# A change to a kernel

A Trainium2 kernel in raw Bass. Each change is traced through the code before it is run; then its result is given, and at the end why.

## The inputs

From the reference program:

~~~python
kernel_name = 'mk_seq_postln_d1_jaxref_r8_eb6085'
_drawn_inputs = setup_inputs
def setup_inputs(seed: int=0):
    np.random.seed(seed)
    _w = jnp.asarray
    def _L0_attn_setup():
        import jax, jax.numpy as jnp
        import numpy as np
        MAX_DIST = 8
        GUIDANCE_WEIGHT = 0.4
        EPS_MAG = 1e-06
        EPS_COS = 1e-08
        EPS_WSUM = 1e-08
        key = jax.random.key(seed)
        k1, k2 = jax.random.split(key)
        embeddings = jax.random.normal(k1, (4, 256, 128), dtype=jnp.float32)
        guidance_trajectories = jax.random.normal(k2, (64, 128), dtype=jnp.float32)
        return {'embeddings': embeddings, 'guidance_trajectories': guidance_trajectories}
    _L0_attn_in = _L0_attn_setup()
    def _L0_ffn_setup():
        import jax, jax.numpy as jnp
        import numpy as np
        B, S, D, F, E = (4, 256, 128, 512, 8)
        LN_EPS = 1e-05
        key = jax.random.key(seed)
        ks = jax.random.split(key, 6)
        sc = 0.02
        return {'x': jax.random.normal(ks[0], (B, S, D), dtype=jnp.float32), 'Wr': jax.random.normal(ks[1], (D, E), dtype=jnp.float32) * sc, 'br': jnp.zeros((E,), jnp.float32), 'ln_g': jnp.ones((D,), jnp.float32), 'ln_b': jnp.zeros((D,), jnp.float32), 'W1': jax.random.normal(ks[2], (E, D, F), dtype=jnp.float32) * sc, 'b1': jnp.zeros((E, F), jnp.float32), 'W2': jax.random.normal(ks[3], (E, F, D), dtype=jnp.float32) * sc, 'b2': jnp.zeros((E, D), jnp.float32)}
    _L0_ffn_in = _L0_ffn_setup()
    _d = {'L0_attn_embeddings': _L0_attn_in['embeddings'], 'L0_attn_guidance_trajectories': _L0_attn_in['guidance_trajectories'], 'L0_ffn_Wr': _L0_ffn_in['Wr'], 'L0_ffn_br': _L0_ffn_in['br'], 'L0_ffn_ln_g': _L0_ffn_in['ln_g'], 'L0_ffn_ln_b': _L0_ffn_in['ln_b'], 'L0_ffn_W1': _L0_ffn_in['W1'], 'L0_ffn_b1': _L0_ffn_in['b1'], 'L0_ffn_W2': _L0_ffn_in['W2'], 'L0_ffn_b2': _L0_ffn_in['b2']}
    _x0 = _d['L0_attn_embeddings']
    _d['L0_attn_embeddings'] = jax.random.normal(jax.random.fold_in(jax.random.key(seed), 1), (16, 256, 128), dtype=_x0.dtype)
    del _x0
    return _d
def setup_inputs(seed=0):
    import zlib
    import numpy as np
    out = dict(_drawn_inputs(seed))
    spreads = {'L0_ffn_br': (0.0, 0.376),
     'L0_ffn_ln_g': (1.0, 0.6),
     'L0_ffn_ln_b': (0.0, 0.8),
     'L0_ffn_b1': (0.0, 0.8),
     'L0_ffn_b2': (0.0, 0.463)}
    factors = {'L0_ffn_Wr': 2.717, 'L0_ffn_W1': 4.831, 'L0_ffn_W2': 3.854}
    for name, (base, spread) in spreads.items():
        noise = np.random.default_rng([zlib.crc32(name.encode()), seed]).standard_normal(out[name].shape)
        drawn = base * np.exp(spread * noise) if base else spread * noise
        out[name] = jnp.asarray(drawn.astype(out[name].dtype))
    for name, factor in factors.items():
        out[name] = (out[name] * factor).astype(out[name].dtype)
    return out
~~~

## The kernel

This version passes the check below. Parts that the changes do not touch are left out, as marked.

~~~python
from contextlib import ExitStack
import numpy as np
import concourse.bass as bass
from concourse import mybir
F32 = mybir.dt.float32
F16 = mybir.dt.float16
BF16 = mybir.dt.bfloat16
I32 = mybir.dt.int32
ALU = mybir.AluOpType
ACT = mybir.ActivationFunctionType
AX = mybir.AxisListType
P = 128
B, S, D = 16, 256, 128
T = B * S
E, FF = 8, 512
FC = FF // P
G = 64
W = 8
NT = 4
NU = T // (NT * P)
REG = T + P
PADROW = E * REG
# ... lines 23 to 28 stand in the diff
C_BAND = 0
C_ID = C_BAND + 4 * P
C_LT = C_ID + P
# ... lines 32 to 35 left out
C_EID = C_TOK + NU * NT
# ... lines 37 to 56 left out
def build(nc, x, guide, wr, br, ln_g, ln_b, w1, b1, w2, b2, cst, rows, out):
    with ExitStack() as ctx:
        def sb(name, shape, dt=F32):
            return ctx.enter_context(nc.sbuf_tensor(name, shape, dt))
        def sem(name):
            return ctx.enter_context(nc.semaphore(name))
        bank = [ctx.enter_context(nc.psum_tensor(f"bank{i}", [P, 512], F32)) for i in range(8)]
# ... lines 64 to 66 left out
        ones = sb("ones", [P, P])
# ... lines 68 to 76 left out
        gb = sb("gb", [P, 2])
        gbs = sb("gbs", [P, 2])
        W1 = sb("W1", [P, E, FF])
        W2 = sb("W2", [P, E, FC, D])
        W1h = [sb(f"W1h{c}", [P, E, P], F16) for c in range(FC)]
        W1l = [sb(f"W1l{c}", [P, E, P], F16) for c in range(FC)]
        W2h = [sb(f"W2h{c}", [P, E, D], F16) for c in range(FC)]
        W2l = [sb(f"W2l{c}", [P, E, D], F16) for c in range(FC)]
        bias = sb("bias", [96, FF + D])
# ... lines 86 to 93 stand in the diff
        Dd = [sb(f"Dd{i}", [P, 2, 2, D]) for i in range(3)]
        sq = sb("sq", [P, D])
        N = [sb(f"N{i}", [P, NT, D]) for i in range(2)]
# ... lines 97 to 104 left out
        half = sb("minus_half", [P, NT])
        st = [sb(f"st{i}", [P, 12, NT]) for i in range(3)]
        Y = [sb(f"Y{i}", [P, NT, D]) for i in range(2)]
        bn = sb("bn", [P, NT, 6])
        mv = [sb(f"mv{i}", [P, NT, 2]) for i in range(2)]
        R = [sb(f"R{i}", [P, NT, ROW]) for i in range(4)]
# ... lines 111 to 117 left out
        rt = sb("rt", [P, 4, NT])
# ... lines 119 to 128 left out
        blk = sb("blk", [P, 3, NB])
        blk_e = sb("blk_e", [P, 4 * (-(-NB // 4))], I32)
        blk_row = sb("blk_row", [P, 4 * (-(-NB // 4))], I32)
# ... lines 132 to 141 stand in the diff
        hh = [sb(f"hh{i}", [P, FF], F16) for i in range(UN)]
        hl = [sb(f"hl{i}", [P, FF], F16) for i in range(UN)]
        z = [sb(f"z{i}", [P, D]) for i in range(UN)]
        bn2 = [sb(f"bn2{i}", [P, 6]) for i in range(UN)]
# ... lines 146 to 169 stand in the diff
        def pair(b):
# ... lines 171 to 176 stand in the diff
                eng.wait_ge(signal, count)
        def steps(stages):
            hi = max(lead for lead, _ in stages)
            lo = min(lead for lead, _ in stages)
            for b in range(-hi, NB - lo):
                for lead, f in stages:
                    if 0 <= b + lead < NB:
                        f(lambda d, turn=(b + lead) // UN: turn + d, (b + lead) % UN)
        def blocks(turn, k):
            return turn * UN + k + 1
        def pads(eng, first, n):
            at = [eng.alloc_register(f"pad_row{e}") for e in range(n)]
            eng.load(at, pad_row[0:1, first:first + n])
            for e in range(n):
                r = eng.snap(at[e], min_val=0, max_val=PADROW - P)
                eng.dma_start(rows[bass.ds(r, P), :], padt[:, :]).then_inc(padded, 16)
        @block.sync
        def _(sp):
            sp.dma_start(X[:, 0:2, :, :], x[0:2].rearrange("b (p c) d -> p b (c d)", c=2).rearrange(
                "p b (c d) -> p b c d", c=2)).then_inc(ld["x0"], 16)
            nxt = x.rearrange("b s d -> (b s) d")
            nv = nxt[2:T, :].rearrange("(n c) d -> n c d", c=2)[:, 0, :]
            def next_rows(b0, b1, which):
                if b1 < B:
                    sp.dma_start(XN[:, b0:b1, :], nv[b0 * P:b1 * P, :].rearrange("(b p) d -> p b d", p=P)).then_inc(ld[which], 16)
                else:
                    sp.dma_start(XN[:, b0:B - 1, :], nv[b0 * P:(B - 1) * P, :].rearrange("(b p) d -> p b d", p=P)).then_inc(ld[which], 16)
                    sp.dma_start(XN[0:P - 1, B - 1, :], nv[(B - 1) * P:B * P - 1, :]).then_inc(ld[which], 16)
                    sp.dma_start(XN[P - 1:P, B - 1, :], nxt[T - 1:T, :]).then_inc(ld[which], 16)
            next_rows(0, 2, "x0")
            sp.dma_start(C[:, :], cst).then_inc(ld["cst"], 16)
            for n, (a, b) in enumerate(((2, 6), (6, 10), (10, 16)), 1):
                sp.dma_start(X[:, a:b, :, :], x[a:b].rearrange("b (p c) d -> p b c d", c=2)).then_inc(ld[f"x{n}"], 16)
# ... lines 210 to 224 stand in the diff
            pads(sp, 0, E // 2)
            sp.wait_ge(s["table"], 1)
            sp.wait_ge(padded, 16 * (E + 1))
            for i in range(4):
                sp.wait_ge(scattered[i], 16 * NT * (NU // 4))
            held_row = [sp.alloc_register(f"row{i}") for i in range(2 * UN)]
            row = {}
            def load_rows(first):
                n, half = min(UN, NB - first), first // UN % 2 * UN
# ... lines 234 to 248 stand in the diff
        def _(pool):
            pool.memset(bias[:, :], 0.0)
# ... lines 251 to 257 stand in the diff
                pool.memset(R[i][:, :, D + 3:D + 4], 0.0)
            pool.memset(ones[:, :], 1.0)
            pool.memset(ones16[:, :], 1.0)
            pool.memset(gdz[:, D:D + 1], 1.0).then_inc(s["zeroed"], 1)
            pool.wait_ge(s["zeroed"], 1)
            pool.memset(padt[:, D + 2:D + 3].bitcast(I32), T).then_inc(s["pads_ready"], 1)
            def mag_roots(u):
# ... lines 265 to 271 left out
                pool.tensor_tensor(rmag[u % 2][:, :], guarded[:, :], half[:, :], ALU.pow).then_inc(s["rmag"], 1)
            def std_roots(u):
                pool.wait_ge(s["var_in"], u + 1)
                pool.tensor_tensor(rstd[u % 2][:, :], var_in[u % 2][:, 0, :], half[:, :], ALU.pow).then_inc(s["rstd"], 1)
                pool.wait_ge(s["var2_in"], u + 1)
                if u >= 4:
# ... lines 278 to 285 stand in the diff
                    pool.indirect_dma_start(
                        out=rows[:, :], out_offset=bass.IndirectOffsetOnAxis(ap=place[u % 4][:, k:k + 1], axis=0),
                        in_=R[u % 4][:, k, :], in_offset=None).then_inc(scattered[u % 4], 16)
            pool.wait_ge(s["guide_sq"], 1)
            pool.tensor_scalar(gst[:, 1:2], gst[:, 0:1], EPS_COS ** 2, None, ALU.max).then_inc(s["guide_sq"], 1)
            pool.wait_ge(s["guide_sq"], 2)
            pool.tensor_tensor(gst[:, 2:3], gst[:, 1:2], half[0:G, 0:1], ALU.pow).then_inc(s["guide_norm"], 1)
            pool.wait_ge(ld["cst"], 16)
            for i in range(-1, NU + 4):
                if i + 1 < NU:
# ... lines 296 to 318 stand in the diff
            pe.wait_ge(ld["cst"], 16)
            pe.transpose(log_ps[:, 128:128 + G], gdn[:, :], ident[0:G, 0:G]).then_inc(s["guideT_ps"], 1)
            def infl(u):
# ... lines 322 to 325 left out
                    m = pe.matmul(tile_of(infl_ps, k), ET[u % 2][:, k * P:(k + 1) * P], gdz[:, :], start=True, stop=True)
                m.then_inc(s["infl_ps"], 1)
            def xT_(u):
# ... lines 329 to 336 stand in the diff
            def nT_(u):
                pe.wait_ge(s["n"], u + 1)
                if u >= 1:
                    pe.wait_ge(s["nT_sb"], u)
                for k in range(NT):
                    m = pe.transpose(nT_ps[:, k * P:(k + 1) * P], N[u % 2][:, k, :], ident)
# ... lines 343 to 350 left out
                                      start=a == 0, stop=a == 1)
                m.then_inc(s["traj_ps"], 1)
            def logits(u):
# ... lines 354 to 360 stand in the diff
                    m = pe.matmul(log_ps[:, k * E:(k + 1) * E], xT[:, k * P:(k + 1) * P], Wr[:, :], start=True, stop=True)
                m.then_inc(s["logits_ps"], 1)
            def sims(u):
                pe.wait_ge(s["nT_sb"], u + 1)
                if u == 0:
                    pe.wait_ge(s["guideT"], 1)
# ... lines 367 to 369 left out
            def rank(u):
                pe.wait_ge(s["onehot"], u + 1)
                if u >= 1:
                    pe.wait_ge(s["counted"], u)
                pe.matmul(rank_ps, lt16[:, :], oh16[:, :, :], start=True, stop=False)
                pe.matmul(rank_ps, ones16[:, :], carry16[:, :].unsqueeze(1).to_broadcast([P, NT, E]), start=False, stop=False)
                for k in range(1, NT):
# ... lines 377 to 395 stand in the diff
                    rank(i - 3)
                if i < NU:
                    infl(i)
                if 2 <= i <= NU + 1:
                    xT_(i - 2)
            pe.wait_ge(s["counted"], NU)
            pe.matmul(log_ps[:, 300:300 + E], ones16[:, :], carry16[:, :], start=True, stop=True).then_inc(s["tot_ps"], 1)
            pe.wait_ge(s["table"], 1)
            pe.wait_ge(s["split_lo"], 1)
            def b_xT(count, k):
                pe.wait_ge(t["xs"][k], count(1))
                pe.transpose(bank[7 * (k % 2)][:, 0:P], xs[k][:, :], ident).then_inc(every["xT_ps"], 1)
            held_expert = [pe.alloc_register(f"expert{i}") for i in range(2 * UN)]
            expert = {}
            def load_experts(first):
                n, half = min(UN, NB - first), first // UN % 2 * UN
# ... lines 412 to 418 left out
            def b_h(count, k):
# ... lines 420 to 429 left out
                m.then_inc(every["h_ps"], 1)
            def b_y(count, k):
# ... lines 432 to 440 left out
                m.then_inc(every["y_ps"], 1)
            steps([(1, b_h), (4, b_xT), (0, b_next), (0, b_y)])
        @block.scalar
        def _(act):
            act.dma_start(gd[:, :], guide).then_inc(ld["guide"], 16)
            act.wait_ge(s["zeroed"], 1)
            act.activation(warm[:, 0:1], epsc[:, :], ACT.Tanh)
            def sumsq(u):
                act.wait_ge(s["diff"], u + 1)
                for k in range(NT):
                    a = act.activation(sq[:, :], Dd[u % 3][:, k // 2, k % 2, :], ACT.Square, accum_out=sumsq_in[u % 2][:, k:k + 1])
                    act.drain()
                act.nop().then_inc(s["sumsq"], 1)
            def tanh(u):
                act.wait_ge(s["mags"], u + 1)
                act.activation(st[u % 3][:, MT, :], st[u % 3][:, MAG, :], ACT.Tanh, scale=2.0).then_inc(s["tanh"], 1)
            def np_(u):
                act.wait_ge(s["scales"], u + 1)
# ... lines 459 to 462 left out
                act.activation(V[u % 3][:, :, D], st[u % 3][:, MT, :], ACT.Identity).then_inc(s["np"], 1)
            def nT_(u):
# ... lines 465 to 467 left out
                act.activation(nT[:, :], nT_ps[:, :], ACT.Identity).then_inc(s["nT_sb"], 1)
            def et(u):
# ... lines 470 to 472 left out
                act.activation(ET[u % 2][:, :], sims_ps[0:G, :], ACT.Exp, scale=2.0).then_inc(s["ET"], 1)
            def x1(u):
                act.wait_ge(s["x1c"], u + 1)
                if u >= 4:
                    act.wait_ge(scattered[u % 4], 16 * NT * (u // 4))
                for k in range(NT):
                    a = act.activation(R[u % 4][:, k, 0:D], Y[u % 2][:, k, :], ACT.Identity,
                                       scale=rstd[u % 2][:, k:k + 1], bias=st[u % 3][:, WR, k:k + 1])
                a.then_inc(s["x1"], 1)
            def xT_(u):
                act.wait_ge(s["xT_ps"], u + 1)
                if u >= 1:
                    act.wait_ge(s["logits_ps"], u)
                act.activation(xT[:, :], xT_ps[:, :], ACT.Identity).then_inc(s["xT_sb"], 1)
# ... lines 487 to 492 stand in the diff
                act.activation(W2h[c][:, :, :], W2[:, :, c, :], ACT.Identity, scale=scl[:, 2:3]).then_inc(s["split_hi"], 1)
# ... lines 494 to 501 stand in the diff
                    rexp(i - 3)
                if 0 <= i + 1 < NU:
                    tanh(i + 1)
                if 2 <= i <= NU + 1:
                    x1(i - 2)
                if i + 2 < NU:
                    sumsq(i + 2)
                if 2 <= i <= NU + 1:
# ... lines 510 to 518 stand in the diff
            act.wait_ge(s["pad_rows"], 1)
# ... lines 520 to 527 stand in the diff
            def b_xh(count, k):
# ... lines 529 to 541 stand in the diff
            dve.wait_ge(ld["guide"], 16)
            dve.wait_ge(s["zeroed"], 1)
            tt(gdn[:, :], gd[:, :], gd[:, :], ALU.mult)
            ts(gdz[:, 0:D], gd[:, :], GUIDE, None, ALU.mult)
            dve.drain()
            dve.tensor_reduce(gst[:, 0:1], gdn[:, :], AX.X, ALU.add).then_inc(s["guide_sq"], 1)
            def guide():
                dve.wait_ge(s["guide_norm"], 1)
                ts(gdn[:, :], gd[:, :], gst[:, 2:3], None, ALU.mult).then_inc(s["guided"], 1)
                dve.wait_ge(ld["cst"], 16)
                dve.tensor_copy(lt16[:, :], C[:, C_LT:C_LT + P])
                dve.wait_ge(s["guideT_ps"], 1)
                dve.tensor_copy(gdT[:, :], log_ps[:, 128:128 + G]).then_inc(s["guideT"], 1)
            def diff(u):
                g = [0, 1, 1, 2, 2, 3, 3, 3][u]
                dve.wait_ge(ld[f"x{g}"], 32 if g < 3 else 64)
# ... lines 558 to 561 left out
                tt(Dd[u % 3][:, :, 1, :], XN[:, b, :], X[:, b, 1, :], ALU.subtract).then_inc(s["diff"], 1)
            def window(i):
                v, y, r, g = i - 1, i - 2, i - 3, i - 4
                do_v, do_y, do_r, do_g = 0 <= v < NU, 0 <= y < NU, 0 <= r < NU, 0 <= g < NU
                sv, sy = st[v % 3], st[y % 3]
                if do_g:
                    dve.tensor_reduce(cnt[:, :], oh[:, :, :].rearrange("p k e -> p e k"), AX.X, ALU.add)
                    dve.wait_ge(s["exped"], g + 1)
                    dve.tensor_reduce(rt[:, 2, :], ex[:, :, :], AX.X, ALU.add)
                    dve.wait_ge(s["rank_ps"], g + 1)
                    tt(pl[:, :, :], rank_ps.rearrange("p (k e) -> p k e", k=NT), C[:, C_REG:C_REG + E].unsqueeze(1).to_broadcast([P, NT, E]), ALU.add)
                if do_y:
                    dve.wait_ge(s["traj_ps"], y + 1)
                    for h in range(2):
                        ts(sy[:, WI, 2 * h:2 * h + 2].unsqueeze(2), pair(traj_ps[h])[:, :, D:D + 1], EPS_WSUM, None, ALU.max)
                if do_v:
# ... lines 578 to 584 stand in the diff
                    dve.reciprocal(sy[:, SS, :], sy[:, WI, :])
# ... lines 586 to 597 stand in the diff
                    dve.wait_ge(s["np"], v + 1)
                    for k in range(NT):
                        a = stt(V[v % 3][:, k, 0:D], tile_of(infl_ps, k)[:, 0:D], sv[:, Q, k:k + 1], V[v % 3][:, k, 0:D], ALU.mult, ALU.add)
                    a.then_inc(s["V"], 1)
                if do_y:
                    if y >= 2:
                        dve.wait_ge(s["x1"], y - 1)
                    for k in range(NT):
                        a = stt(Y[y % 2][:, k, :], tile_of(traj_ps, k)[:, 0:D], sy[:, SS, k:k + 1], X[:, 2 * y + k // 2, k % 2, :],
                                ALU.mult, ALU.add)
                    a.then_inc(s["y"], 1)
# ... lines 609 to 615 stand in the diff
                    dve.tensor_copy(place[g % 4][:, :], rt[:, 3, :]).then_inc(s["placed"], 1)
                if do_y:
                    for k in range(NT):
                        dve.bn_stats(bn[:, k, :], Y[y % 2][:, k, :])
# ... lines 620 to 628 stand in the diff
                    for k in range(NT):
# ... lines 630 to 670 stand in the diff
                if 0 <= u < NU:
                    dve.wait_ge(s["rmag"], u + 1)
                    tt(m[:, MAG, :], sumsq_in[u % 2][:, :], r[:, :], ALU.mult)
                    dve.drain()
                    stt(m[:, INV, :], m[:, MAG, :], EPS_MAG, r[:, :], ALU.is_gt, ALU.mult).then_inc(s["mags"], 1)
                if 0 <= y < NU:
                    dve.wait_ge(s["rstd"], y + 1)
                    stt(st[y % 3][:, WR, :], mv[y % 2][:, :, 0], -1.0, rstd[y % 2][:, :], ALU.mult, ALU.mult).then_inc(s["x1c"], 1)
            def directions(u):
                dve.drain()
                if u >= 2:
                    dve.wait_ge(s["nT_ps"], u - 1)
                for k in range(NT):
                    a = ts(N[u % 2][:, k, :], Dd[u % 3][:, k // 2, k % 2, :], st[u % 3][:, INV, k:k + 1], None, ALU.mult)
# ... lines 685 to 739 stand in the diff
                    tt(bias_r[:, :], bias[:, :], bias3[:, :], ALU.subtract).then_inc(s["bias_rest"], 1)
                else:
                    dve.wait_ge(s["bias_hi"], 2)
                    tt(bias3[64:96, :], bias_r[64:96, :], bias_m[64:96, :], ALU.subtract)
            def split_lo(c):
                dve.wait_ge(s["split_hi"], c + 1)
# ... lines 746 to 756 stand in the diff
                    diff(i + 2)
                if i == -2:
# ... lines 759 to 780 stand in the diff
            ts(nblk_i[:, :], tot[:, :], float(P - 1), None, ALU.add)
            tt(pad_row[:, :], tot[:, :], C[:, C_REG:C_REG + E], ALU.add)
            dve.drain()
            ts(nblk_i[:, :], nblk_i[:, :], 7, None, ALU.arith_shift_right)
            dve.drain().then_inc(s["pad_rows"], 1)
            dve.tensor_copy(nblk[:, :], nblk_i[:, :])
            dve.drain()
            dve.tensor_tensor_scan(cend[:, :], ones[:, 0:E], nblk[:, :], 0.0, ALU.mult, ALU.add)
            ts(jump[:, :], nblk[:, :], -float(P), float(REG), ALU.mult, ALU.add)
            dve.drain()
            tt(past[:, :, :], cend[:, :].unsqueeze(1).to_broadcast([P, NB, E]),
               C[:, C_BLK:C_BLK + NB].unsqueeze(2).to_broadcast([P, NB, E]), ALU.is_le)
            dve.drain()
            dve.tensor_reduce(blk[:, 0, :], past[:, :, :], AX.X, ALU.add)
            tt(past2[:, :, :], past[:, :, :], jump[:, :].unsqueeze(1).to_broadcast([P, NB, E]), ALU.mult)
            dve.drain()
            dve.tensor_reduce(blk[:, 1, :], past2[:, :, :], AX.X, ALU.add)
            ts(blk[:, 0, :], blk[:, 0, :], float(E - 1), None, ALU.min)
            dve.drain()
# ... lines 800 to 802 left out
            dve.drain()
            ts(blk_row[:, 0:NB], blk[:, 2, :], float(PADROW), None, ALU.min)
            dve.drain().then_inc(s["table"], 1)
            for c in range(len(LO_AT), FC):
                split_lo(c)
            dve.drain().then_inc(s["split_lo"], 1)
            def b_xl(count, k):
                dve.wait_ge(t["xh"][k], count(1))
                tt(xl[k][:, :], xt[k][:, :], xh[k][:, :], ALU.subtract).then_inc(t["xl"][k], 1)
            def b_hl(count, k):
                j = (k - 2) % UN
                after(dve, every["bn"], blocks(count((k - 2) // UN), j))
# ... lines 815 to 822 stand in the diff
            def b_mv(count, k):
                if isinstance(count(0), int):
                    dve.wait_ge(every["bn"], blocks(count(0), k))
                dve.bn_aggr(mv2[k][:, :], bn2[k][:, :]).then_inc(every["mv"], 1)
            def b_rec(count, k):
                dve.wait_ge(every["sd"], blocks(count(0), k))
                dve.reciprocal(sd[k][:, 1:2], sd[k][:, 0:1]).then_inc(every["rec"], 1)
            def b_fin(count, k):
# ... lines 831 to 837 stand in the diff
    nc = bacc.Bacc("TRN2", target_bir_lowering=False, num_devices=1)
    arrays, aps = {}, []
# ... lines 840 to 847 left out
    rows = nc.dram_tensor("rows", (PADROW + P, ROW), F32, kind="Internal").ap()
# ... lines 849 to 852 left out
~~~

## The check

Each version is built for the chip and then run in the instruction-level simulator with its race detector on. The run must end, and the outputs must be finite and agree with the reference within bounds. A version can fail by a data race, a semaphore race, a deadlock, NaN or inf, wrong values, a read of memory that it has not written, or a refusal by the build. The simulator fills memory that was never written with NaN and refuses most reads of bytes that still belong to an earlier tile. The race detector takes semaphore waits and drains, with what follows from them, as order. Queue order serves between TensorE's matmuls and transposes, except in the row-tile case below; on another engine it does not order a compute instruction's write after an earlier compute instruction's read, whatever the distance. It also counts as data races, when nothing orders them, two engines on one PSUM bank and 32-partition quadrant, reads included; two matmuls from different row tiles of one tiling mode into one bank and quadrant; and two Pool instructions in which different Q7 cores both read or both write the same 16 partitions, the cores being counted from each operand's start partition. A wait on an engine's compute instruction covers its earlier compute instructions. Most reads of SBUF or PSUM bytes last written under another tensor's name are refused, padding included.

## Change 1, to the kernel above

~~~diff
--- before.py
+++ after.py
@@ -23,6 +23,7 @@
 NB = (T + E * (P - 1)) // P
 ROW = D + 4
 UN = 8
+RN = 16
 LN_EPS = 1e-5
 EPS_MAG, EPS_COS, EPS_WSUM, GUIDE = 1e-6, 1e-8, 1e-8, 0.4
 POW2_MASK = 0x7F800000
@@ -86,8 +87,11 @@
         bias_r = sb("bias_r", [96, FF + D])
         bias_m = sb("bias_m", [96, FF + D], BF16)
         bias3 = sb("bias3", [96, FF + D], BF16)
-        mx = sb("mx", [P, 16])
-        mx4 = sb("mx4", [4, 8])
+        sums = sb("sums", [P, 16])
+        junk = sb("junk", [P, 2 * FF], BF16)
+        norms = sb("norms", [P, 8])
+        roots = sb("roots", [P, 12])
+        gate = sb("gate", [P, NT])
         scl = sb("scl", [P, 16])
         X = sb("X", [P, B, 2, D])
         XN = sb("XN", [P, B, D])
@@ -132,10 +136,8 @@
         pad_row = sb("pad_row", [P, E], I32)
         sel16 = sb("sel16", [96, NB], BF16)
         padt = sb("padt", [P, ROW])
-        XR = [sb(f"XR{i}", [P, ROW]) for i in range(UN)]
-        tok = [sb(f"tok{i}", [P, 1], I32) for i in range(UN)]
+        XR = [sb(f"XR{i}", [P, ROW]) for i in range(RN)]
         xs = [sb(f"xs{i}", [P, D]) for i in range(UN)]
-        cg = [sb(f"cg{i}", [P, 1]) for i in range(UN)]
         xt = [sb(f"xt{i}", [P, P]) for i in range(UN)]
         xh = [sb(f"xh{i}", [P, P], F16) for i in range(UN)]
         xl = [sb(f"xl{i}", [P, P], F16) for i in range(UN)]
@@ -146,24 +148,25 @@
         mv2 = [sb(f"mv2{i}", [P, 2]) for i in range(UN)]
         sd = [sb(f"sd{i}", [P, 2]) for i in range(UN)]
         OUT = [sb(f"OUT{i}", [P, D]) for i in range(UN)]
-        ld = {n: sem("ld_" + n) for n in ("cst", "guide", "small", "x0", "x1", "x2", "x3", "w1", "w2", "bias")}
+        ld = {n: sem("ld_" + n) for n in ("cst", "guide", "small", "x0", "x1", "x2", "x3", "w1", "w2", "bias", "gb")}
         names = ("zeroed diff sumsq guarded rmag var_in rstd var2_in r2 mags tanh scales n np nT_ps nT_sb sims_ps ET "
                  "infl_ps V traj_ps y x1c x1 xT_ps xT_sb logits_ps shifted exped onehot rank_ps placed "
-                 "counted guide_sq guide_norm guided guideT_ps guideT split_hi split_lo maxima maxT_ps max4 maxb_ps max_read scales_w "
+                 "counted guide_sq guide_norm guided guideT_ps guideT split_hi split_lo sums sums_ps gains roots_in roots gated scales_w "
                  "bias_hi bias_rest tot_ps pad_rows table pads_ready").split()
         s = {n: sem(n) for n in names}
         scattered = [sem(f"scattered{i}") for i in range(4)]
         padded = sem("padded")
         names2 = "xs xh xl hl".split()
         t = {n: [sem(f"b_{n}{i}") for i in range(UN)] for n in names2}
-        every = {n: sem("every_" + n) for n in "token xT_ps xt h_ps hh y_ps z bn mv sd rec out".split()}
+        every = {n: sem("every_" + n) for n in "xT_ps xt h_ps hh y_ps z bn mv sd rec out".split()}
         seen = sem("seen")
-        row_loaded = [sem(f"row_loaded{i}") for i in range(UN)]
+        row_loaded = [sem(f"row_loaded{i}") for i in range(RN)]
         stored = [sem(f"stored{i}") for i in range(UN)]
         band = [[C[:, C_BAND + (2 * a + b) * P:C_BAND + (2 * a + b + 1) * P] for b in range(2)] for a in range(2)]
         ident = C[:, C_ID:C_ID + P]
         nT_ps, sims_ps = bank[0], bank[1]
         infl_ps, traj_ps, xT_ps, log_ps = [bank[2], bank[3]], [bank[4], bank[5]], bank[6], bank[7]
+        sums_ps = bank[7][:, 320:336]
         rank_ps = bank[5][:, 300:300 + NT * E]
         def tile_of(banks, k):
             return banks[k // 2][:, (k % 2) * (D + 1):(k % 2 + 1) * (D + 1)]
@@ -171,6 +174,7 @@
             return b[:, 0:2 * (D + 1)].rearrange("p (k d) -> p k d", k=2)
         block = ctx.enter_context(nc.Block())
         MAG, INV, CN, MT, Q, ZI, WI, SS, RV, VP, WR = range(11)
+        HI_AT = (5, 6, 7, 8)
         LO_AT = (7, 9)
         def after(eng, signal, count):
             if not isinstance(count, int) or count > 0:
@@ -210,15 +214,16 @@
                 next_rows(a, b, f"x{n}")
                 if n == 1:
                     sp.dma_start(W1[:, :, :], w1.rearrange("e d f -> d e f")).then_inc(ld["w1"], 16)
+                    sp.wait_ge(s["zeroed"], 1)
+                    for j in range(3):
+                        sp.dma_start(bias[32 * j:32 * j + E, 0:FF], b1).then_inc(ld["bias"], 16)
+                        sp.dma_start(bias[32 * j:32 * j + E, FF:FF + D], b2).then_inc(ld["bias"], 16)
+                    sp.dma_start(gb[:, 0:1], ln_g.rearrange("(d a) -> d a", a=1)).then_inc(ld["gb"], 16)
+                    sp.dma_start(gb[:, 1:2], ln_b.rearrange("(d a) -> d a", a=1)).then_inc(ld["gb"], 16)
+                if n == 2:
+                    sp.dma_start(W2[:, :, :, :], w2.rearrange("e (c p) d -> p e c d", p=P)).then_inc(ld["w2"], 16)
             sp.dma_start(Wr[:, :], wr).then_inc(ld["small"], 16)
             sp.dma_start(brb[:, :], br.rearrange("(a e) -> a e", a=1).to_broadcast([P, E])).then_inc(ld["small"], 16)
-            sp.dma_start(gb[:, 0:1], ln_g.rearrange("(d a) -> d a", a=1)).then_inc(ld["small"], 16)
-            sp.dma_start(gb[:, 1:2], ln_b.rearrange("(d a) -> d a", a=1)).then_inc(ld["small"], 16)
-            sp.dma_start(W2[:, :, :, :], w2.rearrange("e (c p) d -> p e c d", p=P)).then_inc(ld["w2"], 16)
-            sp.wait_ge(s["zeroed"], 1)
-            for j in range(3):
-                sp.dma_start(bias[32 * j:32 * j + E, 0:FF], b1).then_inc(ld["bias"], 16)
-                sp.dma_start(bias[32 * j:32 * j + E, FF:FF + D], b2).then_inc(ld["bias"], 16)
             sp.wait_ge(s["pads_ready"], 1)
             sp.dma_start(rows[PADROW:PADROW + P, :], padt[:, :]).then_inc(padded, 16)
             sp.wait_ge(s["pad_rows"], 1)
@@ -234,15 +239,15 @@
                 sp.load(held_row[half:half + n], blk_row[0:1, first:first + n])
                 for j in range(n):
                     row[first + j] = sp.snap(held_row[half + j], min_val=0, max_val=PADROW)
-            def load(count, k):
-                after(sp, every["z"], blocks(count(-1), k))
-                after(sp, every["token"], blocks(count(-1), k))
-                sp.dma_start(XR[k][:, :], rows[bass.ds(row[count(0) * UN + k], P), :]).then_inc(row_loaded[k], 16)
+            def load(b):
+                if b >= RN:
+                    sp.wait_ge(stored[b % UN], 16 * ((b - RN) // UN + 1))
+                sp.dma_start(XR[b % RN][:, :], rows[bass.ds(row[b], P), :]).then_inc(row_loaded[b % RN], 16)
             load_rows(0)
             for b in range(NB):
                 if b % UN == UN // 2 and b + UN // 2 < NB:
                     load_rows(b + UN // 2)
-                load(lambda d, turn=b // UN: turn + d, b % UN)
+                load(b)
             for k in range(UN):
                 sp.wait_ge(stored[k], 16 * (NB // UN + (k < NB % UN)))
         @block.gpsimd
@@ -251,7 +256,7 @@
             pool.memset(carry[:, :], 0.0)
             pool.memset(carry16[:, :], 0.0)
             pool.memset(padt[:, :], 0.0)
-            pool.memset(mx[:, :], 0.0)
+            pool.memset(sums[:, :], 0.0)
             pool.memset(epsc[:, :], LN_EPS)
             pool.memset(half[:, :], -0.5)
             for i in range(4):
@@ -278,8 +283,12 @@
                     pool.wait_ge(scattered[u % 4], 16 * NT * (u // 4))
                 pool.tensor_tensor(R[u % 4][:, :, D + 1], var_in[u % 2][:, 1, :], half[:, :], ALU.pow)
                 pool.tensor_copy(R[u % 4][:, :, D + 2].bitcast(I32), C[:, C_TOK + u * NT:C_TOK + (u + 1) * NT]).then_inc(s["r2"], 1)
+            def weight_roots():
+                pool.wait_ge(s["roots_in"], 1)
+                pool.tensor_tensor(roots[:, 0:4], norms[:, 0:4], half[:, :], ALU.pow).then_inc(s["roots"], 1)
             def scatter(u):
                 pool.wait_ge(s["placed"], u + 1)
+                pool.wait_ge(s["gated"], u + 1)
                 pool.wait_ge(s["x1"], u + 1)
                 pool.wait_ge(s["r2"], u + 1)
                 for k in range(NT):
@@ -296,23 +305,19 @@
                     mag_roots(i + 1)
                 if 2 <= i <= NU + 1:
                     std_roots(i - 2)
+                if i == 4:
+                    weight_roots()
                 if i >= 4:
                     scatter(i - 4)
-            def token(count, k):
-                pool.wait_ge(row_loaded[k], count(1) * 16)
-                pool.nop().then_inc(seen, 1)
-                after(pool, stored[k], count(0) * 16)
-                pool.nop().then_inc(seen, 1)
-                pool.tensor_scalar(cg[k][:, :], XR[k][:, D:D + 1], scl[:, 3:4], None, ALU.mult)
-                pool.tensor_copy(tok[k][:, :], XR[k][:, D + 2:D + 3].bitcast(I32)).then_inc(every["token"], 1)
             def store(count, k):
-                pool.wait_ge(every["token"], blocks(count(0), k))
-                pool.wait_ge(every["out"], blocks(count(0), k))
+                b = count(0) * UN + k
+                pool.wait_ge(every["out"], b + 1)
+                pool.wait_ge(row_loaded[b % RN], 16 * (b // RN + 1))
                 pool.nop().then_inc(seen, 1)
                 pool.indirect_dma_start(
-                    out=out[:, :], out_offset=bass.IndirectOffsetOnAxis(ap=tok[k][:, 0:1], axis=0),
+                    out=out[:, :], out_offset=bass.IndirectOffsetOnAxis(ap=XR[b % RN][:, D + 2:D + 3].bitcast(I32), axis=0),
                     in_=OUT[k][:, :], in_offset=None, bounds_check=T - 1, oob_is_err=False).then_inc(stored[k], 16)
-            steps([(-3, store), (3, token)])
+            steps([(0, store)])
         @block.tensor
         def _(pe):
             pe.wait_ge(s["guided"], 1)
@@ -329,8 +334,6 @@
                 pe.wait_ge(s["x1"], u + 1)
                 if u >= 1:
                     pe.wait_ge(s["xT_sb"], u)
-                if u == 3:
-                    pe.wait_ge(s["max_read"], 1)
                 for k in range(NT):
                     m = pe.transpose(xT_ps[:, k * P:(k + 1) * P], R[u % 4][:, k, 0:D], ident)
                 m.then_inc(s["xT_ps"], 1)
@@ -354,7 +357,7 @@
                 pe.wait_ge(s["xT_sb"], u + 1)
                 if u == 0:
                     pe.wait_ge(s["guideT"], 1)
-                    pe.wait_ge(ld["small"], 64)
+                    pe.wait_ge(ld["small"], 32)
                 if u >= 1:
                     pe.wait_ge(s["shifted"], u)
                 for k in range(NT):
@@ -377,19 +380,16 @@
                     m = pe.matmul(rank_ps[:, k * E:], ones16[:, :], oh16[:, 0:NT - k, :], start=False, stop=k == NT - 1)
                 m.then_inc(s["rank_ps"], 1)
             for i in range(0, NU + 3):
-                if i == 5:
-                    pe.wait_ge(s["maxima"], 1)
-                    pe.wait_ge(s["xT_sb"], 3)
-                    pe.transpose(xT_ps[0:4, 0:P], mx[:, 0:4], ident).then_inc(s["maxT_ps"], 1)
+                if i == 4:
+                    pe.wait_ge(s["sums"], 6)
+                    pe.wait_ge(s["gains"], 1)
+                    pe.matmul(sums_ps, ones[:, :], sums[:, :], start=True, stop=True).then_inc(s["sums_ps"], 1)
                 if i < NU:
                     nT_(i)
                 if i >= 3:
                     logits(i - 3)
                 if i < NU:
                     sims(i)
-                if i == 5:
-                    pe.wait_ge(s["max4"], 1)
-                    pe.matmul(xT_ps[:, P:P + 4], ones[0:4, :], mx4[:, 0:4], start=True, stop=True).then_inc(s["maxb_ps"], 1)
                 if 1 <= i <= NU:
                     traj(i - 1)
                 if i >= 3:
@@ -487,6 +487,27 @@
             def rexp(u):
                 act.wait_ge(s["shifted"], u + 1)
                 act.activation(ex[:, :, :], lg[:, :, :], ACT.Exp).then_inc(s["exped"], 1)
+            def squares_w1(q):
+                if q == 0:
+                    act.wait_ge(ld["w1"], 16)
+                act.activation(junk[:, :], W1[:, 2 * q:2 * q + 2, :], ACT.Square, accum_out=sums[:, 8 + q:9 + q])
+                act.drain()
+                if q % 2:
+                    act.nop().then_inc(s["sums"], 1)
+            def squares_w2(q):
+                if q == 0:
+                    act.wait_ge(ld["w2"], 16)
+                act.activation(junk[:, :], W2[:, 2 * q:2 * q + 2, :, :], ACT.Square, accum_out=sums[:, 4 + q:5 + q])
+                act.drain()
+                if q % 2:
+                    act.nop().then_inc(s["sums"], 1)
+            def squares_bias():
+                act.wait_ge(ld["bias"], 96)
+                act.wait_ge(ld["gb"], 32)
+                act.activation(junk[0:96, 0:FF], bias[:, 0:FF], ACT.Square, accum_out=sums[0:96, 12:13])
+                act.drain()
+                act.nop().then_inc(s["sums"], 1)
+                act.activation(sums[:, 13:15], gb[:, :], ACT.Square).then_inc(s["sums"], 1)
             def weights_hi(c):
                 act.wait_ge(s["scales_w"], 1)
                 act.activation(W1h[c][:, :, :], W1[:, :, c * P:(c + 1) * P], ACT.Identity, scale=scl[:, 1:2])
@@ -494,8 +515,16 @@
             for i in range(-2, NU + 3):
                 if 0 <= i < NU:
                     nT_(i)
-                if i >= NU - 1:
-                    weights_hi(i - NU + 1)
+                if 0 <= i < 2:
+                    squares_w1(2 * i)
+                    squares_w1(2 * i + 1)
+                if i == 2:
+                    squares_bias()
+                if 2 <= i < 4:
+                    squares_w2(2 * i - 4)
+                    squares_w2(2 * i - 3)
+                if i in HI_AT:
+                    weights_hi(HI_AT.index(i))
                 if 0 <= i < NU:
                     et(i)
                 if i >= 3:
@@ -510,9 +539,10 @@
                     xT_(i - 2)
                 if 0 <= i + 1 < NU:
                     np_(i + 1)
-                if i == 7:
+                if i == 5:
+                    act.wait_ge(s["scales_w"], 1)
                     act.activation(bias3[:, :], bias[:, :], ACT.Identity).then_inc(s["bias_hi"], 1)
-                if i == 8:
+                if i == 6:
                     act.wait_ge(s["bias_rest"], 1)
                     act.activation(bias_m[:, :], bias_r[:, :], ACT.Identity)
                     act.activation(bias3[32:64, :], bias_r[32:64, :], ACT.Identity).then_inc(s["bias_hi"], 1)
@@ -520,8 +550,9 @@
             pads(act, E // 2, E // 2)
             act.activation(warm[:, 1:2], epsc[:, :], ACT.Sqrt)
             def b_xs(count, k):
-                act.wait_ge(row_loaded[k], count(1) * 16)
-                act.activation(xs[k][:, :], XR[k][:, 0:D], ACT.Identity, scale=XR[k][:, D + 1:D + 2]).then_inc(t["xs"][k], 1)
+                x = count(0) * UN + k
+                act.wait_ge(row_loaded[x % RN], 16 * (x // RN + 1))
+                act.activation(xs[k][:, :], XR[x % RN][:, 0:D], ACT.Identity, scale=XR[x % RN][:, D + 1:D + 2]).then_inc(t["xs"][k], 1)
             def b_xt(count, k):
                 act.wait_ge(every["xT_ps"], blocks(count(0), k))
                 act.activation(xt[k][:, :], bank[7 * (k % 2)][:, 0:P], ACT.Identity, scale=gbs[:, 0:1], bias=gbs[:, 1:2]).then_inc(every["xt"], 1)
@@ -529,13 +560,12 @@
                 act.wait_ge(every["xt"], blocks(count(0), k))
                 act.activation(xh[k][:, :], xt[k][:, :], ACT.Identity).then_inc(t["xh"][k], 1)
             def b_hh(count, k):
-                act.wait_ge(every["token"], blocks(count(0), k))
                 act.wait_ge(every["h_ps"], blocks(count(0), k))
                 act.activation(hh[k][:, :], bank[1 + k % 4][:, :], ACT.Relu).then_inc(every["hh"], 1)
             def b_sd(count, k):
                 act.wait_ge(every["mv"], blocks(count(0), k))
                 act.activation(sd[k][:, 0:1], mv2[k][:, 1:2], ACT.Sqrt, bias=epsc[:, 0:1]).then_inc(every["sd"], 1)
-            steps([(5, b_xs), (1, b_hh), (4, b_xt), (-1, b_sd), (4, b_xh)])
+            steps([(5, b_xs), (1, b_hh), (4, b_xt), (-2, b_sd), (4, b_xh)])
         @block.vector
         def _(dve):
             tt, ts, stt = dve.tensor_tensor, dve.tensor_scalar, dve.scalar_tensor_tensor
@@ -578,7 +608,7 @@
                     dve.wait_ge(s["infl_ps"], v + 1)
                     for h in range(2):
                         dve.reciprocal(sv[:, ZI, 2 * h:2 * h + 2].unsqueeze(2), pair(infl_ps[h])[:, :, D:D + 1])
-                if i == 6:
+                if i == 4:
                     scales(0)
                 dve.drain()
                 if do_y:
@@ -586,12 +616,10 @@
                 if do_v:
                     tt(sv[:, Q, :], sv[:, ZI, :], sv[:, MT, :], ALU.mult)
                 if do_g:
-                    if g >= 4:
-                        dve.wait_ge(scattered[g % 4], 16 * NT * (g // 4))
                     tt(pl[:, :, :], pl[:, :, :], oh[:, :, :], ALU.mult)
-                    dve.reciprocal(R[g % 4][:, :, D], rt[:, 2, :])
+                    dve.reciprocal(gate[:, :], rt[:, 2, :])
                     tt(carry[:, :], carry[:, :], cnt[:, :], ALU.add)
-                if i == 6:
+                if i == 4:
                     scales(1)
                 dve.drain()
                 if do_v:
@@ -609,7 +637,7 @@
                 if do_g:
                     dve.tensor_reduce(rt[:, 3, :], pl[:, :, :], AX.X, ALU.add)
                     dve.tensor_copy(carry16[:, :], carry[:, :]).then_inc(s["counted"], 1)
-                if i == 6:
+                if i == 4:
                     scales(2)
                 dve.drain()
                 if do_g:
@@ -620,9 +648,9 @@
                 if do_r:
                     dve.wait_ge(s["logits_ps"], r + 1)
                     if r == 0:
-                        dve.wait_ge(ld["small"], 64)
+                        dve.wait_ge(ld["small"], 32)
                     tt(lg[:, :, :], log_ps[:, 0:NT * E].rearrange("p (k e) -> p k e", k=NT), brb[:, :].unsqueeze(1).to_broadcast([P, NT, E]), ALU.add)
-                if i == 6:
+                if i == 4:
                     scales(3)
                 dve.drain()
                 if do_y:
@@ -630,41 +658,48 @@
                         dve.bn_aggr(mv[y % 2][:, k, :], bn[:, k, :])
                 if do_r:
                     dve.tensor_reduce(rt[:, 0, :], lg[:, :, :], AX.X, ALU.max)
-                if i == 6:
+                if i == 4:
                     scales(4)
                 dve.drain()
                 if do_y:
                     ts(var_in[y % 2][:, 0, :], mv[y % 2][:, :, 1], LN_EPS, None, ALU.add).then_inc(s["var_in"], 1)
                 if do_r:
                     tt(lg[:, :, :], lg[:, :, :], rt[:, 0, :].unsqueeze(2).to_broadcast([P, NT, E]), ALU.subtract).then_inc(s["shifted"], 1)
-                if i == 6:
+                if i == 4:
                     scales(5)
                 dve.drain()
                 if do_y:
                     dve.reciprocal(sy[:, RV, :], var_in[y % 2][:, 0, :])
                 if do_r:
                     stt(oh[:, :, :], lg[:, :, :], 0.0, C[:, C_REV:C_REV + E].unsqueeze(1).to_broadcast([P, NT, E]), ALU.is_ge, ALU.mult)
-                if i == 6:
+                if i == 4:
                     scales(6)
                 dve.drain()
                 if do_y:
                     tt(sy[:, VP, :], mv[y % 2][:, :, 1], sy[:, RV, :], ALU.mult)
                 if do_r:
                     dve.tensor_reduce(rt[:, 1, :], oh[:, :, :], AX.X, ALU.max)
-                if i == 6:
+                if i == 4:
                     scales(7)
                 dve.drain()
                 if do_y:
                     ts(var_in[y % 2][:, 1, :], sy[:, VP, :], LN_EPS, None, ALU.add).then_inc(s["var2_in"], 1)
                 if do_r:
                     tt(oh[:, :, :], oh[:, :, :], rt[:, 1, :].unsqueeze(2).to_broadcast([P, NT, E]), ALU.is_equal)
-                if i == 6:
+                if i == 4:
                     scales(8)
                 dve.drain()
                 if do_r:
                     dve.tensor_copy(oh16[:, :, :], oh[:, :, :]).then_inc(s["onehot"], 1)
-                if i == 6:
+                if i == 4:
                     scales(9)
+                    dve.drain()
+                    scales(10)
+                    dve.drain()
+                if do_g:
+                    if g >= 4:
+                        dve.wait_ge(scattered[g % 4], 16 * NT * (g // 4))
+                    ts(R[g % 4][:, :, D], gate[:, :], scl[:, 3:4], None, ALU.mult).then_inc(s["gated"], 1)
             def factors(i):
                 u, y = i + 1, i - 2
                 m, r = st[u % 3], rmag[u % 2]
@@ -685,55 +720,46 @@
                 a.then_inc(s["n"], 1)
                 dve.wait_ge(s["tanh"], u + 1)
                 stt(st[u % 3][:, CN, :], st[u % 3][:, MT, :], 1.0 - GUIDE, st[u % 3][:, INV, :], ALU.mult, ALU.mult).then_inc(s["scales"], 1)
-            def maxima1(q):
-                if q == 0:
-                    dve.wait_ge(ld["w1"], 16)
-                dve.tensor_reduce(mx[:, 4 + q:5 + q], W1[:, 2 * q:2 * q + 2, :], AX.XY, ALU.max, apply_absolute_value=True)
-            def maxima2(q):
-                if q == 0:
-                    dve.wait_ge(ld["w2"], 16)
-                dve.tensor_reduce(mx[:, 8 + q:9 + q], W2[:, 2 * q:2 * q + 2, :, :], AX.XYZ, ALU.max, apply_absolute_value=True)
-                if q == 3:
-                    dve.wait_ge(ld["bias"], 96)
-                    dve.drain()
-                    stt(mx[:, 12:14], gb[:, :], -1.0, gb[:, :], ALU.mult, ALU.max)
-                    dve.tensor_reduce(mx[:, 1:2], mx[:, 4:8], AX.X, ALU.max)
-                    dve.tensor_reduce(mx[:, 2:3], mx[:, 8:12], AX.X, ALU.max)
-                    dve.tensor_reduce(mx[0:96, 3:4], bias[:, 0:FF], AX.X, ALU.max, apply_absolute_value=True)
-                    dve.drain()
-                    stt(mx[:, 0:1], mx[:, 12:13], 11.5, mx[:, 13:14], ALU.mult, ALU.add).then_inc(s["maxima"], 1)
-            def power(dst, src, k, second):
-                if second:
-                    return ts(dst.bitcast(I32), dst.bitcast(I32), -1.0, float((254 + k) << 23), ALU.mult, ALU.add)
-                return ts(dst.bitcast(I32), src.bitcast(I32), POW2_MASK, None, ALU.bitwise_and)
+            def gain_sums():
+                dve.wait_ge(s["sums"], 6)
+                ts(sums[:, 0:4], sums[:, 8:12], sums[:, 13:14], None, ALU.mult).then_inc(s["gains"], 1)
+            QX, QH, Q2, Q1 = range(4)
+            INVX, SCL1 = 4, 5
             def scales(step):
-                v = scl[:, 8:12]
+                n, q = norms, roots
+                col = lambda tile, c: tile[:, c:c + 1]
                 if step == 0:
-                    power(scl[:, 0:1], v[:, 0:1], 5, False)
-                    power(scl[:, 2:3], v[:, 2:3], 8, False)
+                    dve.wait_ge(s["sums_ps"], 1)
+                    dve.tensor_reduce(n[:, 1:4], sums_ps[:, 0:12].rearrange("p (g k) -> p g k", g=3), AX.X, ALU.add)
+                    dve.tensor_copy(n[:, 5:8], sums_ps[:, 12:15])
                 elif step == 1:
-                    power(scl[:, 0:1], v[:, 0:1], 5, True)
-                    power(scl[:, 2:3], v[:, 2:3], 8, True)
+                    stt(col(n, 0), col(n, 6), 132.0, col(n, 7), ALU.mult, ALU.add)
+                    stt(col(n, 4), col(n, 3), col(n, 7), col(n, 5), ALU.mult, ALU.add)
                 elif step == 2:
-                    tt(scl[:, 12:13], v[:, 3:4], scl[:, 0:1], ALU.mult)
-                    ts(scl[:, 13:14], v[:, 1:2], 0.5, None, ALU.mult)
+                    stt(col(n, 1), col(n, 1), 128.0, col(n, 4), ALU.mult, ALU.add)
                 elif step == 3:
-                    stt(scl[:, 14:15], scl[:, 12:13], 2.0 ** -13, scl[:, 13:14], ALU.mult, ALU.max)
+                    ts(n[:, 0:4], n[:, 0:4], 2.0 ** -60, None, ALU.max).then_inc(s["roots_in"], 1)
                 elif step == 4:
-                    power(scl[:, 1:2], scl[:, 14:15], 0, False)
+                    dve.wait_ge(s["roots"], 1)
+                    ts(q[:, 0:4].bitcast(I32), q[:, 0:4].bitcast(I32), POW2_MASK, None, ALU.bitwise_and)
                 elif step == 5:
-                    power(scl[:, 1:2], scl[:, 14:15], 0, True)
+                    ts(col(q, INVX).bitcast(I32), col(q, QX).bitcast(I32), -1.0, float(254 << 23), ALU.mult, ALU.add)
+                    ts(col(q, SCL1 + 1), col(q, Q1), 2.0 ** 15, None, ALU.mult)
+                    ts(col(scl, 0), col(q, QX), 2.0 ** 10, None, ALU.mult)
+                    ts(col(scl, 2), col(q, Q2), 2.0 ** 15, None, ALU.mult)
                 elif step == 6:
-                    tt(scl[:, 4:5], scl[:, 0:1], scl[:, 1:2], ALU.mult)
+                    stt(col(q, SCL1), col(q, QH), 2.0 ** 5, col(q, INVX), ALU.mult, ALU.mult)
                     ts(gbs[:, :], gb[:, :], scl[:, 0:1], None, ALU.mult)
                 elif step == 7:
+                    tt(scl[:, 1:2], col(q, SCL1), col(q, SCL1 + 1), ALU.min)
+                elif step == 8:
+                    tt(scl[:, 4:5], scl[:, 0:1], scl[:, 1:2], ALU.mult)
+                elif step == 9:
                     tt(scl[:, 5:6], scl[:, 4:5], scl[:, 2:3], ALU.mult)
                     ts(bias[:, 0:FF], bias[:, 0:FF], scl[0:96, 4:5], None, ALU.mult)
-                elif step == 8:
-                    power(scl[:, 3:4], scl[:, 5:6], 0, False)
-                    ts(bias[:, FF:FF + D], bias[:, FF:FF + D], scl[0:96, 5:6], None, ALU.mult)
-                elif step == 9:
-                    power(scl[:, 3:4], scl[:, 5:6], 0, True).then_inc(s["scales_w"], 1)
+                elif step == 10:
+                    ts(scl[:, 3:4].bitcast(I32), scl[:, 5:6].bitcast(I32), -1.0, float(254 << 23), ALU.mult, ALU.add)
+                    ts(bias[:, FF:FF + D], bias[:, FF:FF + D], scl[0:96, 5:6], None, ALU.mult).then_inc(s["scales_w"], 1)
             def split_bias(piece):
                 if piece == 0:
                     dve.wait_ge(s["bias_hi"], 1)
@@ -746,11 +772,8 @@
                 stt(W1l[c][:, :, :], W1[:, :, c * P:(c + 1) * P], scl[:, 1:2], W1h[c][:, :, :], ALU.mult, ALU.subtract)
                 stt(W2l[c][:, :, :], W2[:, :, c, :], scl[:, 2:3], W2h[c][:, :, :], ALU.mult, ALU.subtract)
             for i in range(-2, NU + 4):
-                if i == 5:
-                    dve.wait_ge(s["maxT_ps"], 1)
-                    dve.tensor_reduce(mx4[:, 4:5], xT_ps[0:4, 0:P], AX.X, ALU.max)
-                    dve.drain()
-                    ts(mx4[:, 0:4], ident[0:4, 0:4], mx4[:, 4:5], None, ALU.mult).then_inc(s["max4"], 1)
+                if i == 4:
+                    gain_sums()
                 if i >= 1:
                     window(i)
                 if i + 2 < NU:
@@ -759,22 +782,12 @@
                     guide()
                 if i >= -1:
                     factors(i)
-                if 2 <= i < 5:
-                    maxima2(i - 2)
-                if i == 4:
-                    maxima2(3)
-                if i == 5:
-                    dve.wait_ge(s["maxb_ps"], 1)
-                    ts(scl[:, 8:12], xT_ps[:, P:P + 4], 2.0 ** -40, None, ALU.max).then_inc(s["max_read"], 1)
-                if 8 <= i <= 9:
-                    split_bias(i - 8)
+                if 6 <= i <= 7:
+                    split_bias(i - 6)
                 if i in LO_AT:
                     split_lo(LO_AT.index(i))
                 if 0 <= i + 1 < NU:
                     directions(i + 1)
-                if 0 <= i < 2:
-                    maxima1(2 * i)
-                    maxima1(2 * i + 1)
             dve.wait_ge(s["tot_ps"], 1)
             dve.tensor_copy(tot[:, :], log_ps[:, 300:300 + E])
             dve.drain()
@@ -815,8 +828,9 @@
                 dve.wait_ge(every["hh"], blocks(count(0), k))
                 stt(hl[k][:, :], bank[1 + k % 4][:, :], 0.0, hh[k][:, :], ALU.max, ALU.subtract).then_inc(t["hl"][k], 1)
             def b_z(count, k):
+                x = (count(0) * UN + k) % RN
                 dve.wait_ge(every["y_ps"], blocks(count(0), k))
-                stt(z[k][:, :], bank[5 + k % 2][:, 0:D], cg[k][:, :], XR[k][:, 0:D], ALU.mult, ALU.add).then_inc(every["z"], 1)
+                stt(z[k][:, :], bank[5 + k % 2][:, 0:D], XR[x][:, D:D + 1], XR[x][:, 0:D], ALU.mult, ALU.add).then_inc(every["z"], 1)
             def b_bn(count, k):
                 dve.wait_ge(every["z"], blocks(count(0), k))
                 dve.bn_stats(bn2[k][:, :], z[k][:, :]).then_inc(every["bn"], 1)
@@ -831,7 +845,7 @@
                 after(dve, stored[k], count(0) * 16)
                 dve.wait_ge(every["rec"], blocks(count(0), k))
                 ts(OUT[k][:, :], z[k][:, :], mv2[k][:, 0:1], sd[k][:, 1:2], ALU.subtract, ALU.mult).then_inc(every["out"], 1)
-            steps([(1, b_hl), (-1, b_mv), (-2, b_rec), (0, b_z), (-2, b_fin), (0, b_bn), (4, b_xl)])
+            steps([(1, b_hl), (-1, b_mv), (0, b_z), (-2, b_rec), (0, b_bn), (-2, b_fin), (4, b_xl)])
 def kernel(**inputs):
     import concourse.bacc as bacc
     from concourse.bass_utils import run_bass_kernel_spmd
~~~

### Trace

1. The diff, hunk by hunk.
 - Constants: `RN = 16`.
 - Buffers: `mx`, `mx4`, `tok` and `cg` go. `sums`, `junk`, `norms`, `roots` and `gate` come, and `XR` grows to 16 slots.
 - Semaphores: the `max*` set and `token` go. `gb`, `sums`, `sums_ps`, `gains`, `roots_in`, `roots` and `gated` come. `sums_ps` is bank 7, columns 320:336.
 - sync: bias, `gb` and W2 loads move earlier. `load(b)` waits on `stored`.
 - gpsimd: `weight_roots` at i == 4, `gated` in `scatter`, and `store` reads the token from `XR`.
 - tensor: a matmul into `sums_ps` at i == 4 replaces the transpose and broadcast. The `max_read` wait leaves `xT_`, and `small` drops to 32.
 - scalar: squares with `accum_out`, `HI_AT`, bias steps at 5 and 6, new block stages.
 - vector: `scales` moves from window 6 to window 4 and gains a step 10. The gate is written last, `gain_sums` is added, and `b_z` reads the gate from `XR`.

2. Loads. `ld["small"]` now receives `Wr` and `brb`, 2 × 16 = 32, and both waits say 32. `ld["gb"]` gets 32, `ld["bias"]` gets 6 × 16 = 96, and `squares_bias` waits for both. The bias DMAs come after `zeroed`, so they follow the memset. These counts agree.

3. `sums`. Pool zeroes all 16 columns before `zeroed`, and ACT waits on `zeroed`. W1 fills 8:12 and W2 fills 4:8. The bias fills column 12 on 96 partitions, and `gb` fills 13:15. Column 15 stays 0. Increments are 2 (W1) + 2 (bias, gb) + 2 (W2) = 6, the last at ACT i = 3. `gain_sums` waits for 6 and writes 0:4. The PE waits for 6 and for `gains`. Everything the matmul reads is written. `junk` is flat [P, 1024] against a [P, 2, 512] input: equal element counts, and the Trainium skill does not say how the builder compares such shapes.

4. Who reads `sums_ps`, and can the PE touch bank 7 meanwhile? DVE reads it in `scales(0)`, window 4, after `s["sums_ps"]` reaches 1. After that matmul the PE runs `nT_(4)`, then `logits(1)`, which writes `log_ps`, also bank 7.
 - `nT_(4)` waits for `n` ≥ 5, made by `directions(4)` at DVE i = 3, and `nT_sb` ≥ 4, made by ACT at i = 3.
 - `logits(1)` waits for `xT_sb` ≥ 2, made by ACT `xT_(1)` at i = 3, and `shifted` ≥ 1, made in window 3.
 None of these follows the DVE read of `sums_ps`. The Trainium skill's PSUM page says a TensorE write and a VectorE access in one bank and quadrant collide even at different columns. The old guard, `max_read`, is gone. So the `scales(0)` read and the `logits(1)` write lack an order.

5. Before that matmul the order is sound. `gains` is incremented after window 3, where `logits(0)` was read, so the PE write follows that read.

6. The roots handshake. DVE `scales(3)` increments `roots_in`. Pool `weight_roots` waits for `roots_in` ≥ 1, writes `roots` 0:4 and increments `roots`. DVE `scales(4)` executes `dve.wait_ge(s["roots"], 1)`. Can Pool get to `weight_roots` by then? Pool's loop body at i = 4 is, in order: `mag_roots(5)`, `std_roots(2)`, `weight_roots()`, `scatter(0)`.

7. `std_roots(2)` begins with `pool.wait_ge(s["var_in"], u + 1)`, that is `var_in` ≥ 3. DVE increments `var_in` once per window with y = i - 2: window 2 makes it 1, window 3 makes it 2, window 4 makes it 3. The third increment is therefore inside window 4.

8. Where in window 4? The printed order is: `bn_aggr` and the `rt[:, 0, :]` reduction, then `if i == 4: scales(4)`, then `dve.drain()`, then `ts(var_in[y % 2][:, 0, :], ...).then_inc(s["var_in"], 1)`. The wait on `roots` is ahead of the third `var_in` increment.

9. Closing the cycle with numbers. DVE at `scales(4)`: `roots` = 0, needs 1. Only `weight_roots` increments `roots`. Pool at `std_roots(2)`: `var_in` = 2, needs 3. Only the DVE line after `scales(4)` increments it. Both engines issue in order, and a wait stops what follows it. Could Pool lag or run ahead so that it escapes? Its program order fixes `std_roots(2)` before `weight_roots`, so no timing helps. The cycle holds on every schedule.

10. Does DVE actually reach `scales(4)`? Window 4 waits for `exped` 1, `rank_ps` 1, `traj_ps` 3 and `infl_ps` 4, all issued by PE or ACT at their i = 3. `sums_ps` comes at PE i = 4, with ACT's sums done at i = 3. `np` ≥ 4 is ACT's `np_(3)` at i = 2. `x1` ≥ 1 is ACT's `x1(0)`. `logits_ps` ≥ 2 is `logits(1)`. Nothing there needs Pool's i = 4. DVE arrives and stays.

11. Remaining places, briefly. `scl[:, 3:4]` is written in step 10 and drained before the gate multiply. `scatter` waits on `gated`. The reuse of `XR` slot b % 16 waits for the store of b - 16, itself after `out`. `store` waits on `row_loaded` before it reads the token. The exponent arithmetic uses 254 << 23 on powers of two, exact in fp32.

12. Weighing. Two faults stand. The bank 7 access lacks order in window 4, and the Pool and DVE wait cycle in the same window can never be passed. The second does not depend on timing and prevents any run from ending, so it ranks first. A report of the bank 7 conflict before the stop is the main alternative. The forecast is a hang: DVE waiting on `roots`, Pool on `var_in`.

Verdict before the run: it deadlocks (chance of passing: 2 in 100).

### Result

The version failed with a data race.

~~~text
PsumBankConflict: PSUM bank conflict (core 0): PE WRITE(bank7) and the earlier DVE READ(bank7) both use PSUM bank 7, partitions 0-31, and nothing orders them: the earlier instruction is DVE instruction #131 and engine PE is only synchronized with DVE instructions through #122.
Prior Instruction I-4996 : DVE TensorCopy out=[dt.float32@norms_set+5:[[8, 128], [1, 3]]] in=[dt.float32@bank7_set+332:[[512, 128], [1, 3]]] 
Current Instruction I-1026 :  PE Matmult wait:S[shifted]>=1 out=[dt.float32@bank7_set:[[512, 128], [1, 8]]] in=[dt.float32@Wr_set:[[8, 128], [1, 8]], dt.float32@xT_set:[[512, 128], [1, 128]]] start_tensor_calc=True stop_tensor_calc=True tile_size=(128, 128) tile_position=(0, 0) 
~~~

## Trying a fix

Step 4 found it: DVE #131, the `sums_ps` copy in `scales(0)`, races PE's `logits(1)`, synchronized only through #122. PE needs a signal from that copy; `roots_in` comes after DVE's `logits_ps` wait. Step 9's cycle also stands, so `weight_roots()` must precede `std_roots(2)`.

~~~diff
--- before.py
+++ after.py
@@ -152,5 +152,5 @@
         names = ("zeroed diff sumsq guarded rmag var_in rstd var2_in r2 mags tanh scales n np nT_ps nT_sb sims_ps ET "
                  "infl_ps V traj_ps y x1c x1 xT_ps xT_sb logits_ps shifted exped onehot rank_ps placed "
-                 "counted guide_sq guide_norm guided guideT_ps guideT split_hi split_lo sums sums_ps gains roots_in roots gated scales_w "
+                 "counted guide_sq guide_norm guided guideT_ps guideT split_hi split_lo sums sums_ps sums_read gains roots_in roots gated scales_w "
                  "bias_hi bias_rest tot_ps pad_rows table pads_ready").split()
         s = {n: sem(n) for n in names}
@@ -304,8 +304,8 @@
                 if i + 1 < NU:
                     mag_roots(i + 1)
+                if i == 4:
+                    weight_roots()
                 if 2 <= i <= NU + 1:
                     std_roots(i - 2)
-                if i == 4:
-                    weight_roots()
                 if i >= 4:
                     scatter(i - 4)
@@ -388,4 +388,6 @@
                     nT_(i)
                 if i >= 3:
+                    if i == 4:
+                        pe.wait_ge(s["sums_read"], 1)
                     logits(i - 3)
                 if i < NU:
@@ -732,5 +734,5 @@
                     dve.wait_ge(s["sums_ps"], 1)
                     dve.tensor_reduce(n[:, 1:4], sums_ps[:, 0:12].rearrange("p (g k) -> p g k", g=3), AX.X, ALU.add)
-                    dve.tensor_copy(n[:, 5:8], sums_ps[:, 12:15])
+                    dve.tensor_copy(n[:, 5:8], sums_ps[:, 12:15]).then_inc(s["sums_read"], 1)
                 elif step == 1:
                     stt(col(n, 0), col(n, 6), 132.0, col(n, 7), ALU.mult, ALU.add)
~~~

The copy's increment covers the reduce before it, and `scales(0)` needs only PE work issued before `logits(1)`, so the new wait closes no cycle. Pool can now raise `roots` from `roots_in`, after which DVE reaches the third `var_in`. One semaphore is added. The remaining risk is an ordering that the removed `token` waits once supplied in the block stages; the printed chains seem to replace it, though parts of the PE stages are left out. Chance of passing: 80 in 100.

The patched version passed the check.

The pass confirms the patch as a whole; it was not run on a chip. The `sums_read` wait orders `logits(1)` after both `sums_ps` reads and cures the conflict. It gives up the freedom of `logits(1)`, and of the PE work behind it, to run before window 4's `scales(0)`. No run tested the move of `weight_roots()` alone; the printed order shows that it breaks the cycle of step 9.

## Why change 1 failed

The Trainium skill's PSUM page gives the deciding rule: two engines on one bank and quadrant collide even at different columns. If the accesses overlap, a chip raises `PSUM_COLLISION` and the read may return wrong data (not run). The original kernel combined and broadcast its maxima through `xT_ps`, bank 6, where `pe.wait_ge(s["max_read"], 1)` guarded the next write. The bank 7 read got no counterpart.

The trace in hindsight. Step 12 erred: "The second does not depend on timing and prevents any run from ending, so it ranks first." Being certain was taken for being met first.

Step 10 held the answer: "`logits_ps` ≥ 2 is `logits(1)`." In window 4, `dve.wait_ge(s["logits_ps"], r + 1)` with r = 1 stands before `scales(3)` and `scales(4)`. DVE therefore cannot reach its wait on `roots` until the racing matmul has been issued and finished. The `scales(0)` reads also stand before that point. Both accesses precede the stall, whichever of them runs first.

The cycle of steps 6 to 9 follows from the printed lines, but no run shows it. The patched version lacks it because `weight_roots()` precedes `std_roots(i - 2)`: `roots_in` rises in `scales(3)`, before the third `var_in` increment, so Pool can raise `roots` while DVE waits in `scales(4)`.

To carry over. When a scratch result moves into a PSUM bank that another stage also uses, check that its write and its reads are ordered, directly or through a chain of waits, against every access by another engine to the same bank and quadrant, the next TensorE write included. When a race and a wait cycle both exist, see whether reaching the cycle already requires the racing instruction to run.
